# A change to a kernel

A Trainium2 kernel in raw Bass. Each change is traced through the code before it is run; then its result is given, and at the end why.

## The inputs

From the reference program:

~~~python
kernel_name = 'mk_hybrid_d2_jaxref_r8_9ff8ad'
~~~

The reference program's inputs, by name, type and shape:

~~~text
L0_attn_a_x: float32 [8, 512, 128]
L0_attn_a_proj: float32 [16, 8, 32]
L0_attn_a_w_qkv: float32 [384, 128]
L0_attn_a_w_out: float32 [128, 128]
L0_attn_a_b_out: float32 [128]
L0_attn_a_gamma: float32 [128]
L0_attn_a_beta: float32 [128]
L0_attn_a_w1: float32 [512, 128]
L0_attn_a_b1: float32 [512]
L0_attn_a_w2: float32 [128, 512]
L0_attn_a_b2: float32 [128]
L0_attn_b_qkv_w: float32 [384, 128]
L0_attn_b_qkv_b: float32 [384]
L0_attn_b_proj_w: float32 [128, 128]
L0_attn_b_proj_b: float32 [128]
L0_ffn_prototypes: float32 [32, 128]
L0_ffn_B: float32 [32, 16, 128]
L0_ffn_A: float32 [32, 128, 16]
L0_ffn_bias: float32 [32, 128]
L0_ffn_temp: float32 []
L1_attn_a_W_in: float32 [128, 416]
L1_attn_a_conv_k: float32 [4, 1, 160]
L1_attn_a_theta: float32 [1, 1, 32, 4, 8]
L1_attn_a_decay_slopes: float32 [28]
L1_attn_a_anchor_slopes: float32 [4]
L1_attn_a_score_scale: float32 [32]
L1_attn_a_W_re: float32 [4, 4]
L1_attn_a_W_im: float32 [4, 4]
L1_attn_a_norm_scale: float32 [8]
L1_attn_a_W_out: float32 [128, 128]
L1_attn_b_w_qkv: float32 [128, 3072]
L1_attn_b_w_o: float32 [1024, 128]
L1_attn_b_log_p: float32 [16, 1, 1]
L1_attn_b_log_a: float32 [16, 1, 1]
L1_attn_b_w1: float32 [32, 32]
L1_attn_b_b1: float32 [32]
L1_attn_b_w2: float32 [32, 16]
L1_attn_b_b2: float32 [16]
L1_ffn_W: float32 [128, 128]
L1_ffn_b: float32 [128]
L1_ffn_lora_down: float32 [4, 100]
L1_ffn_lora_up: float32 [50, 4]
L1_ffn_down_aux: float32 [100, 128]
L1_ffn_up_aux: float32 [128, 50]
~~~

## The kernel

This version passes the check below. Parts that the changes do not touch are left out, as marked.

~~~python
from contextlib import ExitStack
import numpy as np
import concourse.bass as bass
from concourse import mybir
F32 = mybir.dt.float32
BF16 = mybir.dt.bfloat16
U32 = mybir.dt.uint32
ALU = mybir.AluOpType
ACT = mybir.ActivationFunctionType
AX = mybir.AxisListType
P = 128
D = 128
T = 512
TT = T // P
EPS_LN = 1e-5
A_HEADS, A_F = 16, 32
A_HD = D // A_HEADS
A_FEATS = A_HEADS * A_F
A_HIDDEN = 4 * D
EPS_ATTN = 1e-8
N_EXPERT, RANK = 32, 16
B_HEADS = 16
B_HD = D // B_HEADS
QUARTER = P // 4
B_SCALE = float(1.0 / np.sqrt(B_HD))
C_K, C_KQ, C_ANCHOR, C_M, C_TAPS = 32, 4, 4, 8, 4
C_H = D // C_K
# ... lines 28 to 31 left out
E_HEADS, E_HD = 16, 64
E_CH = 2 * E_HEADS
QROWS = P // E_HEADS
STEP = 32
TABLE = T + STEP
# ... lines 37 to 42 stand in the diff
    "f": [("f_proto", N_EXPERT), ("f_down", N_EXPERT * RANK), ("f_up", 4 * D), ("f_bias", D), ("f_temp", 1),
          ("expert_no", N_EXPERT), ("f_spread", N_EXPERT * RANK)],
    "b": [("b_q", D), ("b_qrot", D), ("b_k", D), ("b_krot", D), ("b_v", D), ("b_bias", 4), ("b_out", D),
          ("b_cos", T), ("b_sin", T)],
    "c": [("c_key", D), ("c_decay", D), ("c_taps_key", C_TAPS), ("c_taps_decay", C_TAPS), ("c_score_scale", 1),
          ("softplus_in", 3), ("c_theta", C_CHUNKS * P), ("c_qre", C_KQ * P), ("c_qim", C_KQ * P),
          ("c_out", D),
# ... lines 50 to 58 left out
E_PROJ = 5 * E_HEADS * E_HD
def build(nc, x, w_a, w_f, w_b, w_c, w_d, w_e, w_proj, rows, out, last=8):
# ... lines 61 to 63 left out
    with ctx:
# ... lines 65 to 67 left out
        def sem(name):
            return ctx.enter_context(nc.semaphore(name))
        W, weight_tiles = {}, {}
        ARENA = 4096 * 2 + 8192
        arena = sb("arena", ARENA)
        for g, parts in PARTS.items():
            tile = weight_tiles[g] = arena[:, ARENA - WIDTH[g]:] if g == "d" else sb(f"weights_{g}", WIDTH[g])
            at = 0
# ... lines 76 to 78 left out
        row_tile = sb("rows", ROW_WIDTH, parts=1)
        R, at = {}, 0
# ... lines 81 to 83 left out
        ident = W["identity"]
# ... lines 85 to 88 left out
        f_negtinv = sb("f_minus_inverse_temperature", 1)
# ... lines 90 to 97 left out
        X = sb("x", (TT, D))
        XN = sb("x_normed", (TT, D))
        XT = sb("x_normed_feature", T)
        stats = sb("bn_stats", (TT, 6))
        mv = sb("mean_var", (TT, 2))
        varp = sb("var_plus_eps", TT)
        rstd = sb("rstd", TT)
        v_aug = sb("a_values_and_one", (TT, D + 1))
        V = sb("e_values", (TT, E_HEADS, E_HD))
# ... lines 107 to 109 left out
        FREG = sb("mixed_scores", (GROUPS, T))
        proj = FREG[:, :, :].rearrange("p g j -> p (g j)")[:, 0:E_PROJ]
        def carve():
            at = [0]
            def take(*shape):
                n = int(np.prod(shape))
                v = arena[:, at[0]:at[0] + n]
                at[0] += n
                assert at[0] <= ARENA
# ... lines 119 to 123 left out
            return take
# ... lines 125 to 131 stand in the diff
        f_w, f_gate, f_gateT, f_h, f_sq = t(8, TT), t(2 * TT, N_EXPERT), t(T), t(4, T), t(TT, D)
        f_near = t(TT, 2)
        t = carve()
# ... lines 135 to 141 stand in the diff
        b_maxparts, b_maxT = t(24).bitcast(BF16), t(2, P // 2).bitcast(BF16)
        t = carve()
        c_z, c_conv, c_pw, c_inv, c_y = t(2, T + 4), t(2, T), t(T), t(T), t(T)
# ... lines 145 to 148 left out
        QT, KT, S = t(8, T), t(8, T), t(E_HEADS, T)
        REGIONS = [v.rearrange("p a b -> p (a b)") for v in (S, FREG)]
# ... lines 151 to 153 left out
        PS = ctx.enter_context(nc.psum_tensor("banks", [P, 8, 512], F32))
        rows_loaded = sem("rows_loaded")
        w_loaded = {g: sem(f"w_{g}_loaded") for g in PARTS}
        sequence_go = sem("sequence_go")
        x_loaded = sem("x_loaded")
        out_stored = sem("out_stored")
        setup_act = sem("setup_act")
        setup_dve = sem("setup_dve")
        setup_pe = sem("setup_pe")
        setup_pool = sem("setup_pool")
        cleared = []
        def seq_sem(name):
            cleared.append(sem(name))
            return cleared[-1]
# ... lines 168 to 172 left out
        ln_rstd = seq_sem("ln_rstd")
        tr_in = seq_sem("tr_in")
# ... lines 175 to 184 stand in the diff
        f_diff, f_e2, f_gated = seq_sem("f_diff"), seq_sem("f_e2"), seq_sem("f_gated")
        f_gT, f_gTs, f_hp, f_hs, f_gh = seq_sem("f_gT"), seq_sem("f_gTs"), seq_sem("f_hp"), seq_sem("f_hs"), seq_sem("f_gh")
        b_proj, b_vs = seq_sem("b_proj"), seq_sem("b_vs")
# ... lines 188 to 194 stand in the diff
        c_zp, c_zs, c_cv, c_lp, c_pws = seq_sem("c_zp"), seq_sem("c_zs"), seq_sem("c_cv"), seq_sem("c_lp"), seq_sem("c_pws")
# ... lines 196 to 207 left out
        e_tp, e_ptc, e_pv, e_div = seq_sem("e_tp"), seq_sem("e_ptc"), seq_sem("e_pv"), seq_sem("e_div")
# ... lines 209 to 214 stand in the diff
            return T - 1 - (P * ib + QROWS * g)
# ... lines 216 to 219 left out
        def probs_T(ib):
            return REGIONS[ib % 2].rearrange("p (jb i h) -> p jb i h", jb=TT, h=E_HEADS)
        def mixed(ib, g, lo, hi):
            at = T * (4 * (3 - g // 4) + g % 4)
# ... lines 224 to 229 stand in the diff
            def load_x(b):
                sp.dma_start(x_in, x[bass.ds(b, 1)].rearrange("o (t p) d -> p (o t) d", p=P)).then_inc(x_loaded, 16)
            def sequence(b, load_next):
# ... lines 233 to 246 stand in the diff
                            at = 64 * a + B_ROWS
                            sp.dma_start(b_qs[at:at + 3, :, P * ib:P * (ib + 1)],
                                         b_maxT[24 * a:24 * a + 24, ib % 2, :]).then_inc(b_mrows[ib % 2], 16)
                if last >= 7:
                    for ib in range(TT):
                        sp.wait_ge(e_evac, 16 * (ib + 1))
                        for g in range(GROUPS):
                            if g == 4 and ib == 0:
                                sp.wait_ge(e_vp, 8)
                            if g == 4 and ib:
                                sp.wait_ge(e_pv, 2 * ib)
# ... lines 258 to 290 left out
        def _(pool):
            def settle(ins):
                pool_count[0] += 1
                ins.then_inc(pool_step, 1)
                pool.wait_ge(pool_step, pool_count[0])
# ... lines 296 to 302 left out
            def ln(k):
                pool.wait_ge(ln_var, k + 1)
                nc.gpsimd.tensor_tensor(rstd[:, :], varp[:, :], neg_half, ALU.pow).then_inc(ln_rstd, 1)
            def mixture(k, ln_no):
                ln(ln_no)
                pool.wait_ge(f_d2, k + 1)
                d = f_near.rearrange("p t e -> p (t e)")
                nc.gpsimd.tensor_tensor(d, d, const[:, 6:7].to_broadcast([P, TT * 2]), ALU.pow).then_inc(f_dist, 1)
            with pool.Fori(0, B) as b:
                pool_count[0] = 0
                for k in range(3):
                    ln(k)
                if last >= 2:
                    mixture(0, 3)
                if last >= 3:
                    ln(4)
                    pool.wait_ge(tr_in, 4 * TT)
# ... lines 320 to 327 stand in the diff
                    ln(6)
                    for c in range(C_CHUNKS):
# ... lines 330 to 332 left out
                        nc.gpsimd.tensor_tensor(c_pr[:, i, :], c_qr[:, kq, :], c_nr[:, i, :], ALU.mult).then_inc(c_weighted, 1)
                        pool.wait_ge(c_scan, 2 * c + 2)
                        pool.wait_ge(c_qs, 2 * (c // 2) + 2)
                        nc.gpsimd.tensor_tensor(c_pi[:, i, :], c_qi[:, kq, :], c_ni[:, i, :], ALU.mult).then_inc(c_weighted, 1)
                if last >= 6:
                    ln(7)
                if last >= 7:
                    pool.drain().then_inc(front_done, 1)
                    ln(8)
                    for n in range(16):
                        pool.wait_ge(e_rope, n + 1)
                        dst = QT if n % 2 == 0 else KT
# ... lines 345 to 369 left out
        def _(act):
            A = nc.scalar.activation
            act_count = [0]
            def settle(ins):
                act_count[0] += 1
                ins.then_inc(act_step, 1)
                act.wait_ge(act_step, act_count[0])
# ... lines 377 to 392 left out
            A(tmp[0:50, 1, 0:P], PS[0:50, 2, 0:P], ACT.Copy).then_inc(setup_act, 1)
            def feature_layout(k):
                for half in range(2):
                    cols = slice(T // 2 * half, T // 2 * (half + 1))
                    act.wait_ge(tr_psum, TT * k + TT // 2 * (half + 1))
                    A(XT[:, cols], PS[:, 7 - 2 * half, cols], ACT.Copy).then_inc(xT_ready, 1)
            def linear_attention():
                feature_layout(0)
                act.wait_ge(a_proj, 1)
                A(a_qT, PS[:, 0, :], ACT.Copy).then_inc(a_qk, 1)
                act.wait_ge(a_proj, 2)
                A(a_kT, PS[:, 1, :], ACT.Copy).then_inc(a_qk, 1)
# ... lines 405 to 410 stand in the diff
                    A(a_hT[:, c, :], PS[:, c, :], ACT.Gelu, bias=W["a_b1"][:, c:c + 1]).then_inc(a_gelu, 1)
            def mixture(k, tr):
                for tt in range(TT):
                    act.wait_ge(tr_in, TT * tr + tt + 1)
# ... lines 415 to 424 stand in the diff
                feature_layout(3)
                act.wait_ge(b_proj, 3)
                A(b_val[:, :, :, 0:B_HD], PS[:, 4, :].rearrange("p (t h d) -> p t h d", t=TT, h=B_HEADS),
                  ACT.Copy).then_inc(b_vs, 1)
                def maxima_rows(ib):
                    act.wait_ge(b_mT, ib + 1)
                    if ib >= 2:
# ... lines 432 to 438 stand in the diff
                maxima_rows(0)
                for n in range(64):
# ... lines 441 to 452 stand in the diff
            def phase_memory():
                feature_layout(5)
                for j in range(2):
                    act.wait_ge(c_zp, j + 1)
                    A(c_z[:, j, 0:3], const[:, 0:3], ACT.Copy, scale=0.0).then_inc(c_zs, 1)
                    A(c_z[:, j, 3:3 + T], PS[:, j, :], ACT.Copy).then_inc(c_zs, 1)
                act.wait_ge(c_lp, 1)
                A(c_pw, c_pw, ACT.Exp).then_inc(c_pws, 1)
                def rounded(c):
# ... lines 462 to 464 left out
                    A(c_rr[:, c % 2, :], PS[:, c % 2, :], ACT.Copy, bias=MAGIC).then_inc(c_mag, 1)
# ... lines 466 to 543 left out
        def _(dve):
            V_ = nc.vector
            count = [0]
            def settle(ins):
                count[0] += 1
                ins.then_inc(dve_step, 1)
                dve.wait_ge(dve_step, count[0])
            done = [0]
# ... lines 552 to 580 left out
            setup(V_.tensor_copy(ident_bf, ident))
            dve.wait_ge(setup_act, 4)
            setup(V_.tensor_scalar(e_kerple, e_kerple, small[:, 10:11], -1.0, ALU.mult, ALU.mult))
            KERPLE_READY = done[0]
            setup(V_.scalar_tensor_tensor(e_bias_table, e_kerple, W["e_b2"], e_bias_table, ALU.add, ALU.add))
            for half in range(2):
                dve.wait_ge(setup_pe, 5 + half)
# ... lines 588 to 602 stand in the diff
                                           ALU.subtract, ALU.mult)
# ... lines 604 to 624 stand in the diff
                feats = [a_qf[:, c, :] for c in range(4)] + [a_kf[:, c, :] for c in range(4)]
                for n in range(9):
# ... lines 627 to 631 left out
                    if n >= 1:
                        m = n - 1
                        dve.wait_ge(a_exp, m + 1)
                        V_.scalar_tensor_tensor(feats[m], PS[:, 3 + m % 3, :], 0.0, tmp[:, m % 2, :],
                                                ALU.max, ALU.add).then_inc(a_feat, 1)
                mask = W["a_kv_mask"].rearrange("p (c n) -> p c n", c=4)
# ... lines 638 to 664 stand in the diff
                    ins = V_.tensor_scalar(f_d[:, tt, :], f_p2[:, :], f_xx[:, tt:tt + 1], None, ALU.add)
                settle(ins)
                settle(V_.scalar_tensor_tensor(f_d, PS[:, 0, 0:TT * N_EXPERT].rearrange("p (t e) -> p t e", t=TT), 2.0,
                                               f_d, ALU.mult, ALU.subtract))
                settle(V_.tensor_scalar(f_d, f_d, 0.0, None, ALU.min))
# ... lines 670 to 672 left out
                V_.tensor_scalar(f_near, f_top[:, :, 0:2], -1.0, None, ALU.mult).then_inc(f_d2, 1)
# ... lines 674 to 695 left out
            def causal_attention():
# ... lines 697 to 714 left out
                def max_parts(ib):
# ... lines 716 to 720 left out
                    parts = b_maxparts.rearrange("p (a s b) -> p a s b", a=2, s=3)
# ... lines 722 to 793 left out
            def mixed_attention():
# ... lines 795 to 802 left out
                for ib in range(TT):
                    def hidden(n):
                        g = n % GROUPS
                        w, at = width(ib, g), table_at(ib, g)
# ... lines 807 to 830 left out
                    def divide(gq):
                        for g in range(4 * gq, 4 * gq + 4, 2):
                            dve.wait_ge(e_exp, GROUPS * ib + g + 2)
                            settle(V_.reciprocal(e_rs[:, g:g + 2], e_sum[:, g:g + 2]))
                            for k in (g, g + 1):
                                f = mixed(ib, k, 0, width(ib, k))
                                V_.tensor_scalar(f, f, e_rs[:, k:k + 1], None, ALU.mult).then_inc(e_div, 1)
                    divide(0)
                    for k in range(3 * (ib + 1)):
                        gq, jb = k // (ib + 1), k % (ib + 1)
                        if jb == 0:
                            divide(gq + 1)
                        dve.wait_ge(e_tp, first + k + 1)
                        V_.tensor_copy(probs_T(ib)[:, jb, 32 * gq:32 * gq + 32, :].rearrange("p i h -> p (i h)"),
# ... lines 845 to 851 stand in the diff
                linear_attention(b)
                if last >= 2:
                    mixture(0, 3, 3)
                if last >= 3:
                    causal_attention()
# ... lines 857 to 873 left out
        def _(pe):
# ... lines 875 to 895 left out
            def tok(t, tt):
                return t[:, P * tt:P * (tt + 1)]
            def linear_attention():
# ... lines 899 to 906 left out
                for n in range(8):
# ... lines 908 to 911 left out
                    bank = PS[:, 3 + n % 3, :]
# ... lines 913 to 919 left out
                for c in range(4):
                    at = (c % 2) * (D + 1)
                    for tt in range(TT):
                        ins = mm(PS[:, c // 2, at:at + D + 1], a_kf[:, tt, P * c:P * (c + 1)], v_aug[:, tt, :],
# ... lines 924 to 939 stand in the diff
                    mm(PS[:, c, :], W["a_w1"][:, P * c:P * (c + 1)], XT[:, :], start=True, stop=True).then_inc(a_h, 1)
# ... lines 941 to 951 stand in the diff
                for tt in range(TT):
                    d = PS[:, 0, N_EXPERT * tt:N_EXPERT * (tt + 1)]
# ... lines 954 to 962 stand in the diff
                ins.then_inc(f_gT, 1)
                pe.wait_ge(f_gTs, k + 1)
                pe.wait_ge(f_hs, 4 * (k + 1))
                gT = f_gateT[0:N_EXPERT, :]
                for c in range(4):
                    mm(PS[:, 2 + c, :], W["f_spread"][0:N_EXPERT, P * c:P * (c + 1)], gT, start=True, stop=True).then_inc(f_spread_up, 1)
# ... lines 969 to 979 stand in the diff
                for j, name in enumerate(("b_q", "b_qrot", "b_k", "b_krot")):
                    ins = mm(PS[:, j, :], W[name], XT[:, :], start=True, stop=True)
                    if j % 2 == 1:
                        ins.then_inc(b_proj, 1)
                for tt in range(TT):
                    v = PS[:, 4, D * tt:D * (tt + 1)]
                    mm(v, tok(XT, tt), W["b_v"], start=True, stop=False)
                    ins = mm(v, R["ones"], R["b_bv"], start=False, stop=True)
                ins.then_inc(b_proj, 1)
                def scores(ib, h):
                    n, at, blk = 16 * ib + h, 64 * (h % 2), h // 2
                    if n >= 3:
                        pe.wait_ge(b_max, n - 2)
                    mm(PS[:, n % 3, 0:P * (ib + 1)], b_qs[at:at + B_ROWS, blk, P * ib:P * (ib + 1)],
                       b_ks[at:at + B_ROWS, blk, 0:P * (ib + 1)], start=True, stop=False)
                    mm(PS[:, n % 3, P * ib:P * (ib + 1)], ident_bf, causal_mask, start=False, stop=True).then_inc(b_sc, 1)
                def maxima_T(ib):
                    pe.wait_ge(b_mparts, ib + 1)
                    if ib:
                        pe.wait_ge(b_mTs, ib)
                    nc.tensor.transpose(PS[:, 3, :].bitcast(BF16)[0:48, 0:P], b_maxparts, ident_bf).then_inc(b_mT, 1)
                def scores_T(n):
                    ib, h = n // 16, n % 16
                    at, blk = 64 * (h % 2), h // 2
                    rows = slice(at, at + B_ROWS + 3)
                    if n >= 2:
                        pe.wait_ge(b_exp, n - 1)
                    for jb in range(ib + 1):
# ... lines 1008 to 1022 stand in the diff
                    for g in range(4):
# ... lines 1024 to 1030 stand in the diff
                    scores(1, h)
                    if h == 3:
                        maxima_T(0)
                for n in range(64):
                    ib, h = n // 16, n % 16
# ... lines 1036 to 1050 stand in the diff
                    ins = nc.tensor.transpose(PS[:, 4, P * ib:P * (ib + 1)], b_o[:, ib, :], ident)
# ... lines 1052 to 1061 stand in the diff
                for j, name in enumerate(("c_key", "c_decay")):
                    mm(PS[:, j, :], W[name], XT[:, :], start=True, stop=True).then_inc(c_zp, 1)
# ... lines 1064 to 1071 left out
                for c in range(C_CHUNKS):
# ... lines 1073 to 1079 left out
                    if c % 2 == 0:
# ... lines 1081 to 1083 left out
                        mm(PS[:, 4, :], W["c_qre"][:, P * kq:P * (kq + 1)], XT[:, :], start=True, stop=True)
                        mm(PS[:, 5, :], W["c_qim"][:, P * kq:P * (kq + 1)], XT[:, :], start=True, stop=True).then_inc(c_query, 1)
                    if c >= 1:
                        gather(c - 1)
# ... lines 1088 to 1095 stand in the diff
                mm(PS[:, 6, :], w, c_pr[:, c % 2, :], start=c == 0, stop=False)
                mm(PS[:, 6, :], w, c_pi[:, c % 2, :], start=False, stop=c == C_CHUNKS - 1).then_inc(c_sum, 1)
            def adapted_linear(tr):
# ... lines 1099 to 1108 stand in the diff
                pe.wait_ge(e_w, 16)
                n_ch = E_HEADS * E_HD
                for n in range(16):
                    at = 2 * n_ch * (n % 2) + P * (n // 2)
# ... lines 1113 to 1116 left out
                    mm(PS[:, k + 1, :], proj[:, at + n_ch:at + n_ch + P], XT[:, :], start=True, stop=True).then_inc(e_qk, 1)
# ... lines 1118 to 1126 left out
                def scores(ib):
                    w = P * (ib + 1)
                    for h in range(E_HEADS):
# ... lines 1130 to 1132 left out
                        at = 64 * (h % 2)
# ... lines 1134 to 1139 left out
                for ib in range(TT):
                    def mix(n):
                        g = n % GROUPS
                        pe.wait_ge(e_dma[g // 4], 64 * (ib + 1))
                        if g == 0 and ib:
                            pe.wait_ge(e_x, ib)
# ... lines 1146 to 1155 stand in the diff
                        n = GROUPS * ib + g
# ... lines 1157 to 1161 left out
                        for half in range(2):
                            at = 64 * half
# ... lines 1164 to 1169 left out
                    for k in range(4 * (ib + 1)):
                        gq, jb = k // (ib + 1), k % (ib + 1)
# ... lines 1172 to 1197 left out
            with pe.Fori(0, B) as b:
                linear_attention()
                if last >= 2:
                    mixture(0, 2)
                if last >= 3:
                    causal_attention()
                if last >= 4:
                    mixture(1, 4)
                if last >= 5:
                    phase_memory()
# ... lines 1208 to 1223 left out
    return np.ascontiguousarray(np.concatenate(got, axis=1), dtype=np.float32)
def _layout(i):
# ... lines 1226 to 1238 left out
    out["w_a"] = _pack("a", dict(
        a_qkv=g["L0_attn_a_w_qkv"].T, a_features=feats, a_out=g["L0_attn_a_w_out"].T, a_w1=g["L0_attn_a_w1"].T,
        a_w2=g["L0_attn_a_w2"].T.reshape(4, P, D).transpose(1, 0, 2), a_gamma=rep(g["L0_attn_a_gamma"]),
        a_beta=rep(g["L0_attn_a_beta"]), a_b1=g["L0_attn_a_b1"].reshape(4, P).T, identity=eye, a_kv_mask=kv_mask))
    spread = np.zeros((N_EXPERT, N_EXPERT * RANK), f4)
# ... lines 1244 to 1271 left out
    for c in range(C_CHUNKS):
        row = (4 * c + k4) * C_H + hh
# ... lines 1274 to 1289 left out
        c_out=g["L1_attn_a_W_out"], c_steps=steps, c_spread=c_spread, c_gather=c_gather))
# ... lines 1291 to 1299 left out
        half, i4 = i // 4, i % 4
        rows_, cols_ = slice(E_HEADS * i, E_HEADS * (i + 1)), slice(E_CH * i4, E_CH * (i4 + 1))
# ... lines 1302 to 1313 left out
    rows = dict(ones=np.ones(P, f4), a_bo=g["L0_attn_a_b_out"], a_b2=g["L0_attn_a_b2"], b_bv=bias[2 * D:],
                b_bo=g["L0_attn_b_proj_b"], d_b=g["L1_ffn_b"])
# ... lines 1316 to 1331 left out
~~~

## The check

Each version is built for the chip and then run in the instruction-level simulator with its race detector on. The run must end, and the outputs must be finite and agree with the reference within bounds. A version can fail by a data race, a semaphore race, a deadlock, NaN or inf, wrong values, a read of memory that it has not written, or a refusal by the build. The simulator fills memory that was never written with NaN and refuses most reads of bytes that still belong to an earlier tile.

## Change 1, to the kernel above

~~~diff
--- before.py
+++ after.py
@@ -37,6 +37,7 @@
 GROUPS = P // QROWS
 E_SCALE = 1.0 / 8.0
 MASKED = -1e30
+TWO_BF16_ONES = float(np.array([0x3F803F80], np.uint32).view(np.float32)[0])
 PARTS = {
     "a": [("a_qkv", 3 * D), ("a_features", A_FEATS), ("a_out", D), ("a_w1", A_HIDDEN), ("a_w2", A_HIDDEN),
           ("a_gamma", D), ("a_beta", D), ("a_b1", 4), ("identity", P), ("a_kv_mask", 4 * P)],
@@ -125,7 +126,8 @@
         x_in = V[:, :, :, :].rearrange("p t h d -> p (t h d)")[:, 0:TT * D].rearrange("p (t d) -> p t d", t=TT)
         t = carve()
         a_qT, a_kT, a_qf, a_kf = t(T), t(T), t(4, T), t(TT, A_FEATS)
-        a_kvbd, a_zbd, a_attn, a_z = t(4, P), t(4, P), t(T), t(T)
+        a_kvz = t(4, D + A_HEADS)
+        a_token, a_z, a_attn = t(TT, D), t(TT, A_HEADS), t(T)
         a_r, a_hT, a_y = t(TT, D), t(4, T), t(TT, D)
         t = carve()
         f_xx, f_d, f_top, f_idx, f_idxf = t(TT), t(TT, N_EXPERT), t(TT, 8), t(TT, 8), t(TT, 8)
@@ -135,7 +137,7 @@
         b_q, b_k, b_rest = t(T), t(T), t(T)
         b_parts = t(2 * 3, T // 2).bitcast(BF16)
         b_qs, b_ks = t(8, T // 2).bitcast(BF16), t(8, T // 2).bitcast(BF16)
-        b_pT, b_rs, b_o, b_oT = t(4, T), t(16), t(TT, D), t(T)
+        b_pT, b_rs, b_o, b_oT = t(8, T), t(16), t(TT, D), t(T)
         b_val = t(TT * B_HEADS, QUARTER).rearrange("p (t h) d -> p t h d", t=TT)
         b_of = t(T)
         b_negmax, b_maxrest = t(16), t(16)
@@ -175,10 +177,12 @@
         tr_psum = seq_sem("tr_psum")
         xT_ready = seq_sem("xT_ready")
         y_psum = seq_sem("y_psum")
+        x_shifted = seq_sem("x_shifted")
         x_done = seq_sem("x_done")
         a_proj, a_qk, a_v = seq_sem("a_proj"), seq_sem("a_qk"), seq_sem("a_v")
         a_fpre, a_neg, a_exp, a_feat = seq_sem("a_fpre"), seq_sem("a_neg"), seq_sem("a_exp"), seq_sem("a_feat")
         a_kv, a_masked, a_att, a_attn_ready = seq_sem("a_kv"), seq_sem("a_masked"), seq_sem("a_att"), seq_sem("a_attn")
+        a_normed, a_attn_T = seq_sem("a_normed"), seq_sem("a_attn_T")
         a_h, a_gelu = seq_sem("a_h"), seq_sem("a_gelu")
         f_xp, f_xxd, f_d2, f_dist = seq_sem("f_xp"), seq_sem("f_xxd"), seq_sem("f_d2"), seq_sem("f_dist")
         f_spread_up = seq_sem("f_spread_up")
@@ -188,7 +192,7 @@
         b_split, b_ones, b_mparts, b_mT, b_mTs = (seq_sem(n) for n in ("b_split", "b_ones", "b_mparts", "b_mT", "b_mTs"))
         b_mrows = [seq_sem("b_mrows0"), seq_sem("b_mrows1")]
         b_st = seq_sem("b_st")
-        b_spread = seq_sem("b_spread")
+        b_spread = [seq_sem("b_spread_sync"), seq_sem("b_spread_pool")]
         b_sc, b_max, b_exp = seq_sem("b_sc"), seq_sem("b_max"), seq_sem("b_exp")
         b_of_ready, b_oq = seq_sem("b_of_ready"), seq_sem("b_oq")
         b_pv, b_od, b_ot, b_ots = seq_sem("b_pv"), seq_sem("b_od"), seq_sem("b_ot"), seq_sem("b_ots")
@@ -209,6 +213,10 @@
         e_ots, e_y, e_x = seq_sem("e_ots"), seq_sem("e_y"), seq_sem("e_x")
         front_done = seq_sem("front_done")
         cleared_early = [s for s in cleared if s.name[:2] in ("a_", "f_", "b_", "c_")]
+        def y_tile(tt):
+            return PS[:, 6 - 2 * (tt // 2), D * (tt % 2):D * (tt % 2 + 1)]
+        def y_half(half):
+            return PS[:, 6 - 2 * half, 0:2 * D].rearrange("p (t d) -> p t d", t=2)
         def width(ib, g):
             return P * ib + STEP * (g // 4 + 1)
         def table_at(ib, g):
@@ -224,6 +232,13 @@
             return REGIONS[(ib + 1) % 2][:, at + lo:at + hi]
         Q_PARTS, K_PARTS = (0, 0, 1, 0, 2, 1), (0, 1, 0, 2, 0, 1)
         B_ROWS = len(Q_PARTS) * B_HD
+        SPREAD = [(which, part, prod) for which, parts in enumerate((Q_PARTS, K_PARTS))
+                  for part in range(3) for prod in range(6) if parts[prod] == part]
+        POOL_SPREADS = 8
+        def spread(eng, a, which, part, prod):
+            at = 64 * a + B_HD * prod
+            dst = (b_qs, b_ks)[which]
+            return eng.dma_start(dst[at:at + B_HD, :, :], b_parts[64 * a:64 * a + 64, 3 * which + part, :])
         block = ctx.enter_context(nc.Block())
         @block.sync
         def _(sp):
@@ -233,14 +248,11 @@
                 sp.dma_start(proj, w_proj[:, :]).then_inc(e_w, 16)
                 if last >= 3:
                     sp.wait_ge(b_ones, 2)
-                    for which, (parts, dst) in enumerate(((Q_PARTS, b_qs), (K_PARTS, b_ks))):
-                        for part in range(3):
-                            sp.wait_ge(b_split, 3 * which + part + 1)
-                            for prod in range(6):
-                                for a in range(2):
-                                    if parts[prod] == part:
-                                        at = 64 * a + B_HD * prod
-                                        sp.dma_start(dst[at:at + B_HD, :, :], b_parts[64 * a:64 * a + 64, 3 * which + part, :]).then_inc(b_spread, 16)
+                    for n, (which, part, prod) in enumerate(SPREAD):
+                        sp.wait_ge(b_split, 3 * which + part + 1)
+                        spread(sp, 0, which, part, prod).then_inc(b_spread[0], 16)
+                        if n >= POOL_SPREADS:
+                            spread(sp, 1, which, part, prod).then_inc(b_spread[0], 16)
                     for ib in range(TT):
                         sp.wait_ge(b_mTs, ib + 1)
                         for a in range(2):
@@ -320,8 +332,13 @@
                     nc.gpsimd.memset(b_val[:, :, :, B_HD + 1:], 0.0)
                     nc.gpsimd.memset(b_val[:, :, :, B_HD:B_HD + 1], 1.0).then_inc(b_ones, 1)
                     pool.wait_ge(b_ones, 1)
-                    nc.gpsimd.memset(b_ks[32:64, :, :], 1.0)
-                    nc.gpsimd.memset(b_ks[96:128, :, :], 1.0).then_inc(b_ones, 1)
+                    pairs = b_ks.rearrange("p b t -> p (b t)").bitcast(F32)
+                    nc.gpsimd.memset(pairs[32:64, :], TWO_BF16_ONES)
+                    nc.gpsimd.memset(pairs[96:128, :], TWO_BF16_ONES).then_inc(b_ones, 1)
+                    pool.wait_ge(b_ones, 2)
+                    for which, part, prod in SPREAD[:POOL_SPREADS]:
+                        pool.wait_ge(b_split, 3 * which + part + 1)
+                        spread(pool, 1, which, part, prod).then_inc(b_spread[1], 16)
                 if last >= 4:
                     mixture(1, 5)
                 if last >= 5:
@@ -405,6 +422,9 @@
                 for n in range(8):
                     act.wait_ge(a_neg, n + 1)
                     A(tmp[:, n % 2, :], tmp[:, n % 2, :], ACT.Exp).then_inc(a_exp, 1)
+                for half in range(2):
+                    act.wait_ge(a_attn_T, half + 1)
+                    A(a_attn[:, 2 * P * half:2 * P * (half + 1)], PS[:, half, 0:2 * P], ACT.Copy).then_inc(a_attn_ready, 1)
                 feature_layout(1)
                 for c in range(4):
                     act.wait_ge(a_h, c + 1)
@@ -415,10 +435,11 @@
                     A(f_sq[:, tt, :], XN[:, tt, :], ACT.Square, accum_out=f_xx[:, tt:tt + 1]).then_inc(f_xxd, 1)
                 feature_layout(tr)
                 for c in range(4):
+                    if c == 2:
+                        act.wait_ge(f_diff, k + 1)
+                        A(f_w[:, 1, :], f_w[:, 0, :], ACT.Exp, scale=f_negtinv[:, 0:1]).then_inc(f_e2, 1)
                     act.wait_ge(f_hp, 4 * k + c + 1)
-                    A(f_h[:, c, :], PS[:, 2 + c % 2, :], ACT.Copy).then_inc(f_hs, 1)
-                act.wait_ge(f_diff, k + 1)
-                A(f_w[:, 1, :], f_w[:, 0, :], ACT.Exp, scale=f_negtinv[:, 0:1]).then_inc(f_e2, 1)
+                    A(f_h[:, c, :], PS[:, 2 + c, :], ACT.Copy).then_inc(f_hs, 1)
                 act.wait_ge(f_gT, k + 1)
                 A(f_gateT[0:N_EXPERT, :], PS[0:N_EXPERT, 1, :], ACT.Copy).then_inc(f_gTs, 1)
             def causal_attention():
@@ -432,7 +453,7 @@
                         act.wait_ge(b_mrows[ib % 2], 32)
                     A(b_maxT[0:48, ib % 2, :], PS[:, 3, :].bitcast(BF16)[0:48, 0:P], ACT.Copy).then_inc(b_mTs, 1)
                 def outputs_to_sbuf(ib):
-                    act.wait_ge(b_pv, 16 * (ib + 1))
+                    act.wait_ge(b_pv, 4 * (ib + 1))
                     if ib:
                         act.wait_ge(b_oq, ib)
                     A(b_of, PS[:, 6 + ib % 2, :], ACT.Copy).then_inc(b_of_ready, 1)
@@ -441,12 +462,12 @@
                     w = P * (n // 16 + 1)
                     if n % 16 == 8 and n // 16 + 1 < TT:
                         maxima_rows(n // 16 + 1)
-                    if n % 16 == 2 and n > 16:
+                    if n % 16 == 3 and n > 16:
                         outputs_to_sbuf(n // 16 - 1)
                     act.wait_ge(b_st, n + 1)
-                    if n >= 4:
-                        act.wait_ge(b_pv, n - 3)
-                    A(b_pT[:, n % 4, 0:w], PS[:, 4 + n % 2, 0:w], ACT.Exp, scale=B_SCALE).then_inc(b_exp, 1)
+                    if n >= 8 and n % 4 == 0:
+                        act.wait_ge(b_pv, n // 4 - 1)
+                    A(b_pT[:, n % 8, 0:w], PS[:, 4 + n % 2, 0:w], ACT.Exp, scale=B_SCALE).then_inc(b_exp, 1)
                 outputs_to_sbuf(TT - 1)
                 act.wait_ge(b_ot, 1)
                 A(b_oT, PS[:, 4, :], ACT.Copy).then_inc(b_ots, 1)
@@ -588,15 +609,15 @@
                 setup(V_.tensor_scalar(e_hidden_table[:, half, 0:512], PS[:, 4 + half, :], W["e_b1"], None, ALU.add))
                 setup(V_.tensor_scalar(e_hidden_table[:, half, 512:TABLE], PS[:, 6 + half, 0:STEP], W["e_b1"], None, ALU.add))
             assert KERPLE_READY == SETUP_KERPLE and done[0] == SETUP_DVE
-            def ln_stats(k, src):
-                for tt in range(TT):
-                    ins = V_.bn_stats(stats[:, tt, :], src[:, tt, :])
-                settle(ins)
+            def ln_stats(k, src, have_stats=False):
+                if not have_stats:
+                    for tt in range(TT):
+                        ins = V_.bn_stats(stats[:, tt, :], src[:, tt, :])
+                    settle(ins)
                 for tt in range(TT):
                     ins = V_.bn_aggr(mv[:, tt, :], stats[:, tt, :])
                 settle(ins)
                 V_.tensor_scalar(varp[:, :], mv[:, :, 1], EPS_LN, None, ALU.add).then_inc(ln_var, 1)
-                dve.wait_ge(ln_rstd, k + 1)
             def normalise(dst, src, done=None):
                 for tt in range(TT):
                     ins = V_.tensor_scalar(dst[:, tt, :], src[:, tt, :], mv[:, tt, 0:1], rstd[:, tt:tt + 1],
@@ -604,21 +625,27 @@
                     if done is not None:
                         ins.then_inc(done, 1)
                 return ins
-            def layer_norm(k, src=X):
-                ln_stats(k, src)
+            def layer_norm(k, src=X, have_stats=True):
+                ln_stats(k, src, have_stats)
+                dve.wait_ge(ln_rstd, k + 1)
                 normalise(XN, src, tr_in)
-            def add_y(y_no):
-                dve.wait_ge(y_psum, y_no)
-                settle(V_.tensor_tensor(X[:, :, :], PS[:, 6, :].rearrange("p (t d) -> p t d", t=TT), X[:, :, :], ALU.add))
-            def scaled_and_shifted(buf):
-                for name, op in (("a_gamma", ALU.mult), ("a_beta", ALU.add)):
-                    row = W[name].unsqueeze(1).to_broadcast([P, TT, D])
-                    ins = V_.tensor_tensor(buf, buf, row, op)
-                    if name == "a_gamma":
-                        settle(ins)
-                return ins
+            def add_y(y_no, dst=X, src=X):
+                for half in range(2):
+                    tiles = slice(2 * half, 2 * half + 2)
+                    dve.wait_ge(y_psum, 2 * (y_no - 1) + half + 1)
+                    settle(V_.tensor_tensor(dst[:, tiles, :], y_half(half), src[:, tiles, :], ALU.add))
+                    for tt in range(2 * half, 2 * half + 2):
+                        ins = V_.bn_stats(stats[:, tt, :], dst[:, tt, :])
+                settle(ins)
+            def scaled_norm(k, dst, src, shift, done):
+                for tt in range(TT):
+                    ins = V_.scalar_tensor_tensor(src[:, tt, :], src[:, tt, :], mv[:, tt, 0:1], W["a_gamma"], ALU.subtract, ALU.mult)
+                settle(ins)
+                dve.wait_ge(ln_rstd, k + 1)
+                for tt in range(TT):
+                    V_.scalar_tensor_tensor(dst[:, tt, :], src[:, tt, :], rstd[:, tt:tt + 1], shift(tt), ALU.mult, ALU.add).then_inc(done, 1)
             def linear_attention(b):
-                layer_norm(0, x_in)
+                layer_norm(0, x_in, have_stats=False)
                 dve.wait_ge(tr_in, TT)
                 dve.wait_ge(a_proj, 3)
                 V_.tensor_copy(v_aug[:, :, 0:D], PS[:, 2, :].rearrange("p (t d) -> p t d", t=TT)).then_inc(a_v, 1)
@@ -638,27 +665,30 @@
                 for c in range(4):
                     dve.wait_ge(a_kv, 2 * (c // 2) + 2)
                     at = (c % 2) * (D + 1)
-                    V_.tensor_tensor(a_kvbd[:, c, :], PS[:, c // 2, at:at + D], mask[:, c, :], ALU.mult).then_inc(a_masked, 1)
-                    V_.tensor_scalar(a_zbd[:, c, :], mask[:, c, :], PS[:, c // 2, at + D:at + D + 1], None, ALU.mult).then_inc(a_masked, 1)
-                dve.wait_ge(a_att, 2)
-                settle(V_.tensor_scalar(a_z, PS[:, 3, :], EPS_ATTN, None, ALU.add))
-                settle(V_.reciprocal(a_z, a_z))
-                V_.tensor_tensor(a_attn, PS[:, 2, :], a_z, ALU.mult).then_inc(a_attn_ready, 1)
-                dve.wait_ge(y_psum, 1)
-                settle(V_.tensor_tensor(a_r, PS[:, 6, :].rearrange("p (t d) -> p t d", t=TT), XN[:, :, :], ALU.add))
-                ln_stats(1, a_r)
-                settle(normalise(a_r, a_r))
-                scaled_and_shifted(a_r).then_inc(tr_in, TT)
+                    V_.tensor_tensor(a_kvz[:, c, 0:D], PS[:, c // 2, at:at + D], mask[:, c, :], ALU.mult).then_inc(a_masked, 1)
+                    V_.tensor_scalar(a_kvz[:, c, D:], mask[:, c, 0:D:A_HD], PS[:, c // 2, at + D:at + D + 1], None, ALU.mult).then_inc(a_masked, 1)
+                for half in range(2):
+                    tiles = slice(2 * half, 2 * half + 2)
+                    dve.wait_ge(a_att, half + 1)
+                    at = PS[:, 2 + half, 0:2 * (D + A_HEADS)].rearrange("p (t n) -> p t n", t=2)
+                    settle(V_.tensor_scalar(a_z[:, tiles, :], at[:, :, D:], EPS_ATTN, None, ALU.add))
+                    settle(V_.reciprocal(a_z[:, tiles, :], a_z[:, tiles, :]))
+                    V_.tensor_tensor(a_token[:, tiles, :].rearrange("p t (h d) -> p t h d", d=A_HD),
+                                     at[:, :, 0:D].rearrange("p t (h d) -> p t h d", d=A_HD),
+                                     a_z[:, tiles, :].unsqueeze(3).to_broadcast([P, 2, A_HEADS, A_HD]), ALU.mult).then_inc(a_normed, 1)
+                add_y(1, a_r, XN)
+                ln_stats(1, a_r, have_stats=True)
+                scaled_norm(1, a_r, a_r, lambda tt: W["a_beta"], tr_in)
                 dve.wait_ge(tr_in, 2 * TT)
-                dve.wait_ge(y_psum, 2)
-                settle(V_.tensor_tensor(a_y, PS[:, 6, :].rearrange("p (t d) -> p t d", t=TT), a_r, ALU.add))
-                ln_stats(2, a_y)
-                settle(normalise(a_y, a_y))
-                settle(scaled_and_shifted(a_y))
                 dve.wait_ge(out_stored, b * 16 + 1)
-                settle(V_.tensor_tensor(X[:, :, :], x_in, a_y, ALU.add))
+                V_.tensor_tensor(X[:, :, :], x_in, W["a_beta"].unsqueeze(1).to_broadcast([P, TT, D]), ALU.add).then_inc(x_shifted, 1)
+                add_y(2, a_y, a_r)
+                ln_stats(2, a_y, have_stats=True)
+                dve.wait_ge(x_shifted, 1)
+                scaled_norm(2, X, a_y, lambda tt: X[:, tt, :], x_shifted)
+                dve.wait_ge(x_shifted, TT + 1)
             def mixture(k, ln_no, y_no):
-                layer_norm(ln_no)
+                layer_norm(ln_no, have_stats=ln_no > 3)
                 dve.wait_ge(f_xp, k + 1)
                 dve.wait_ge(f_xxd, 4 * (k + 1))
                 for tt in range(TT):
@@ -845,7 +875,9 @@
                                        PS[:, 2 + k % 4, :]).then_inc(e_ptc, 1)
                     dve.wait_ge(e_y, ib + 1)
                     V_.tensor_tensor(X[:, ib, :], PS[:, 7, 0:D], X[:, ib, :], ALU.add).then_inc(e_x, 1)
-                dve.wait_ge(e_x, TT)
+                    dve.wait_ge(e_x, ib + 1)
+                    ins = V_.bn_stats(stats[:, ib, :], X[:, ib, :])
+                settle(ins)
             with dve.Fori(0, B) as b:
                 count[0] = 0
                 dve.wait_ge(x_loaded, b * 16 + 16)
@@ -924,16 +956,25 @@
                                  start=tt == 0, stop=tt == TT - 1)
                     ins.then_inc(a_kv, 1)
                 pe.wait_ge(a_masked, 8)
-                for bank, w in ((2, a_kvbd), (3, a_zbd)):
+                for tt in range(TT):
                     for c in range(4):
-                        ins = mm(PS[:, bank, :], w[:, c, :], a_qf[:, c, :], start=c == 0, stop=c == 3)
-                    ins.then_inc(a_att, 1)
-                pe.wait_ge(a_attn_ready, 1)
-                for tt in range(TT):
-                    y = PS[:, 6, D * tt:D * (tt + 1)]
+                        at = (D + A_HEADS) * (tt % 2)
+                        ins = mm(PS[:, 2 + tt // 2, at:at + D + A_HEADS], tok(a_qf[:, c, :], tt), a_kvz[:, c, :],
+                                 start=c == 0, stop=c == 3)
+                    if tt % 2:
+                        ins.then_inc(a_att, 1)
+                for half in range(2):
+                    pe.wait_ge(a_normed, half + 1)
+                    for tt in range(2 * half, 2 * half + 2):
+                        ins = nc.tensor.transpose(PS[:, half, P * (tt % 2):P * (tt % 2 + 1)], a_token[:, tt, :], ident)
+                    ins.then_inc(a_attn_T, 1)
+                pe.wait_ge(a_attn_ready, 2)
+                for tt in range(TT):
+                    y = y_tile(tt)
                     mm(y, tok(a_attn, tt), W["a_out"], start=True, stop=False)
                     ins = mm(y, R["ones"], R["a_bo"], start=False, stop=True)
-                ins.then_inc(y_psum, 1)
+                    if tt % 2:
+                        ins.then_inc(y_psum, 1)
                 feature_layout(1, a_r)
                 pe.wait_ge(xT_ready, 4)
                 for c in range(4):
@@ -941,11 +982,12 @@
                 pe.wait_ge(a_gelu, 4)
                 w2 = W["a_w2"].rearrange("p (c d) -> p c d", c=4)
                 for tt in range(TT):
-                    y = PS[:, 6, D * tt:D * (tt + 1)]
+                    y = y_tile(tt)
                     for c in range(4):
                         mm(y, tok(a_hT[:, c, :], tt), w2[:, c, :], start=c == 0, stop=False)
                     ins = mm(y, R["ones"], R["a_b2"], start=False, stop=True)
-                ins.then_inc(y_psum, 1)
+                    if tt % 2:
+                        ins.then_inc(y_psum, 1)
             def mixture(k, tr):
                 feature_layout(tr, XN)
                 pe.wait_ge(xT_ready, 2 * (tr + 1))
@@ -954,9 +996,7 @@
                     ins = mm(d, tok(XT, tt), W["f_proto"], start=True, stop=True)
                 ins.then_inc(f_xp, 1)
                 for c in range(4):
-                    if c >= 2:
-                        pe.wait_ge(f_hs, 4 * k + c - 1)
-                    mm(PS[:, 2 + c % 2, :], W["f_down"][:, P * c:P * (c + 1)], XT[:, :], start=True, stop=True).then_inc(f_hp, 1)
+                    mm(PS[:, 2 + c, :], W["f_down"][:, P * c:P * (c + 1)], XT[:, :], start=True, stop=True).then_inc(f_hp, 1)
                 pe.wait_ge(f_gated, k + 1)
                 for tt in range(TT):
                     ins = nc.tensor.transpose(PS[0:N_EXPERT, 1, P * tt:P * (tt + 1)], f_gate[:, tt, :], ident)
@@ -969,11 +1009,12 @@
                 pe.wait_ge(f_gh, 4 * (k + 1))
                 up = W["f_up"].rearrange("p (c d) -> p c d", c=4)
                 for tt in range(TT):
-                    y = PS[:, 6, D * tt:D * (tt + 1)]
+                    y = y_tile(tt)
                     for c in range(4):
                         mm(y, tok(f_h[:, c, :], tt), up[:, c, :], start=c == 0, stop=False)
                     ins = mm(y, gT[:, P * tt:P * (tt + 1)], W["f_bias"][0:N_EXPERT, :], start=False, stop=True)
-                ins.then_inc(y_psum, 1)
+                    if tt % 2:
+                        ins.then_inc(y_psum, 1)
             def causal_attention():
                 feature_layout(3, XN)
                 pe.wait_ge(xT_ready, 8)
@@ -1008,15 +1049,16 @@
                         ins = mm(PS[:, 4 + n % 2, P * jb:P * (jb + 1)], b_ks[rows, blk, P * jb:P * (jb + 1)],
                                  b_qs[rows, blk, P * ib:P * (ib + 1)], start=True, stop=jb < ib)
                     mm(PS[:, 4 + n % 2, P * ib:P * (ib + 1)], ident_bf, causal_mask_T, start=False, stop=True).then_inc(b_st, 1)
-                def times_v(n):
-                    ib, h = n // 16, n % 16
-                    pe.wait_ge(b_exp, n + 1)
-                    if h == 0 and ib >= 2:
+                def times_v(quad):
+                    ib, g = quad // 4, quad % 4
+                    pe.wait_ge(b_exp, 4 * quad + 4)
+                    if g == 0 and ib >= 2:
                         pe.wait_ge(b_od, ib - 1)
-                    at, g = QUARTER * (h % 4), h // 4
-                    o = PS[at:at + QUARTER, 6 + ib % 2, P * g:P * (g + 1)]
                     for jb in range(ib + 1):
-                        ins = mm(o, b_val[:, jb, h, :], b_pT[:, n % 4, P * jb:P * (jb + 1)], start=jb == 0, stop=jb == ib)
+                        for k in range(4):
+                            ins = mm(PS[QUARTER * k:QUARTER * (k + 1), 6 + ib % 2, P * g:P * (g + 1)],
+                                     b_val[:, jb, 4 * g + k, :], b_pT[:, 4 * (quad % 2) + k, P * jb:P * (jb + 1)],
+                                     start=jb == 0, stop=jb == ib)
                     ins.then_inc(b_pv, 1)
                 def outputs_T(ib):
                     pe.wait_ge(b_of_ready, ib + 1)
@@ -1024,7 +1066,8 @@
                         ins = nc.tensor.transpose(PS[:, 6 + ib % 2, P * g:P * (g + 1)], b_of[:, P * g:P * (g + 1)], ident)
                     ins.then_inc(b_oq, 1)
                 pe.wait_ge(b_vs, 1)
-                pe.wait_ge(b_spread, 24 * 16)
+                pe.wait_ge(b_spread[0], (24 - POOL_SPREADS) * 16)
+                pe.wait_ge(b_spread[1], POOL_SPREADS * 16)
                 for h in range(16):
                     scores(0, h)
                 for h in range(16):
@@ -1036,15 +1079,15 @@
                     if h == 0:
                         pe.wait_ge(b_mrows[ib % 2], 32 * (ib // 2 + 1))
                     scores_T(n)
-                    if n:
-                        times_v(n - 1)
+                    if n % 4 == 1 and n > 4:
+                        times_v(n // 4 - 1)
                     if ib + 2 < TT:
                         scores(ib + 2, h)
                     if h == 3 and ib + 1 < TT:
                         maxima_T(ib + 1)
-                    if h == 4 and ib:
+                    if h == 5 and ib:
                         outputs_T(ib - 1)
-                times_v(63)
+                times_v(15)
                 outputs_T(TT - 1)
                 pe.wait_ge(b_od, TT)
                 for ib in range(TT):
@@ -1052,10 +1095,11 @@
                 ins.then_inc(b_ot, 1)
                 pe.wait_ge(b_ots, 1)
                 for tt in range(TT):
-                    y = PS[:, 6, D * tt:D * (tt + 1)]
+                    y = y_tile(tt)
                     mm(y, tok(b_oT, tt), W["b_out"], start=True, stop=False)
                     ins = mm(y, R["ones"], R["b_bo"], start=False, stop=True)
-                ins.then_inc(y_psum, 1)
+                    if tt % 2:
+                        ins.then_inc(y_psum, 1)
             def phase_memory():
                 feature_layout(5, XN)
                 pe.wait_ge(xT_ready, 12)
@@ -1088,8 +1132,9 @@
                 gather(C_CHUNKS - 1)
                 pe.wait_ge(c_silu, 1)
                 for tt in range(TT):
-                    ins = mm(PS[:, 6, D * tt:D * (tt + 1)], tok(c_y, tt), W["c_out"], start=True, stop=True)
-                ins.then_inc(y_psum, 1)
+                    ins = mm(y_tile(tt), tok(c_y, tt), W["c_out"], start=True, stop=True)
+                    if tt % 2:
+                        ins.then_inc(y_psum, 1)
             def gather(c):
                 pe.wait_ge(c_weighted, 2 * c + 2)
                 w = W["c_gather"][:, P * c:P * (c + 1)]
@@ -1099,10 +1144,11 @@
                 feature_layout(tr, XN)
                 pe.wait_ge(xT_ready, 2 * (tr + 1))
                 for tt in range(TT):
-                    y = PS[:, 6, D * tt:D * (tt + 1)]
+                    y = y_tile(tt)
                     mm(y, tok(XT, tt), d_weight[:, :], start=True, stop=False)
                     ins = mm(y, R["ones"], R["d_b"], start=False, stop=True)
-                ins.then_inc(y_psum, 1)
+                    if tt % 2:
+                        ins.then_inc(y_psum, 1)
             def mixed_attention():
                 feature_layout(7, XN)
                 pe.wait_ge(xT_ready, 16)
@@ -1146,10 +1192,8 @@
                         if n >= 2:
                             pe.wait_ge(e_hadd, n - 1)
                         for half in range(2):
-                            rows_ = slice(64 * half, 64 * half + 64)
-                            ins = mm(PS[:, 2 + 2 * (n % 2) + half, 0:width(ib, g)],
-                                     W["e_mix_scores"][rows_, P * half:P * (half + 1)],
-                                     mixed(ib, g, 0, width(ib, g))[rows_, :], start=True, stop=True)
+                            ins = mm(PS[:, 2 + 2 * (n % 2) + half, 0:width(ib, g)], W["e_mix_scores"][:, P * half:P * (half + 1)],
+                                     mixed(ib, g, 0, width(ib, g)), start=True, stop=True)
                         ins.then_inc(e_m1, 1)
                     mix(GROUPS * ib)
                     for g in range(GROUPS):
~~~

### Trace

1. Hunks in order.
- Constant `TWO_BF16_ONES`.
- Arena: `a_kvz` and `a_token` replace `a_kvbd` and `a_zbd`, and `a_z` shrinks; `b_pT` goes from 4 to 8 slots.
- Semaphores: `x_shifted`, `a_normed`, `a_attn_T` are new; `b_spread` becomes a pair.
- `y_tile`/`y_half`: y lies in bank 6 (tiles 0, 1) and bank 4 (tiles 2, 3).
- The `SPREAD` list is shared by sync and Pool; the Pool memset is done as fp32.
- ACT: `a_attn` copies; `f_e2` moved up; `f_h` from four banks; `b_pv` counted per quad.
- DVE: statistics inside `add_y`, `scaled_norm`, per-token normalisation, statistics in mixed attention.
- PE: token-major attention, transposes, y halves, quads in `times_v`, full-K `mix`.

2. Arena space. Phase b in fp32 words: 1536 (q, k, rest) + 1536 (parts) + 4096 (qs, ks) + 4096 (`b_pT`) + 16 + 512 + 512 + 2048 (`b_val`) + 512 + 32 + 24 + 128 = 15048. `ARENA` is 16384, so `assert at[0] <= ARENA` holds. Phase a shrinks: 576 + 512 + 64 + 512 replaces 2048. The "d" weights share the arena tail, but S with QT and KT already covers all 16384 words in each sequence.

3. Linear attention shapes. `a_kvz[:, c, 0:D]` takes the masked kv; `mask[:, c, 0:D:A_HD]` gives 16 columns, one per head of 8. Each token tile produces 144 columns. Two tiles take 288 fp32 of one bank, under 512. Do the two start flags in a bank clash? Tile 0's four matmuls end before tile 1's first, so a cleared bit meets no open group. `a_att` reaches 1 after tile 1 and 2 after tile 3, matching `wait_ge(a_att, half + 1)`.

4. Bank reuse there. The transposes write banks 0 and 1, which held kv. `pe.wait_ge(a_masked, 8)` follows all DVE reads of those banks. While DVE reads bank 3 for half 1, PE writes bank 0. ACT copies bank `half` after `a_attn_T`, on columns 0:256 for two 128-column transposes. The later `a_h` matmuls write banks 0 to 3: banks 0 and 1 are released by `a_attn_ready` 2, banks 2 and 3 by `a_normed` 2, both waited on PE.

5. Is the normalising `tensor_tensor` legal? Its one PSUM tensor input is `at`; `a_z` is in SBUF with a stride-0 broadcast to [P, 2, 16, 8]. The Trainium skill's PSUM page allows a VectorE instruction at most one PSUM tensor input, so this stands. The output `a_token` is fp32 SBUF. Both `a_z` steps are settled first.

6. y counts. Every y site now gives two increments: y 1 gives 1, 2; y 2 gives 3, 4; y 3 gives 5, 6. `add_y` waits `2 * (y_no - 1) + half + 1`, which agrees. DVE reads bank 6 while PE fills bank 4. Who used bank 4 before each y?
- Phase a: features, consumed before kv.
- Mixture: spread results, behind `f_gh`.
- Causal: `b_oT` source, behind `b_ots`.
- Memory: queries, behind `c_weighted`, itself behind `c_qs`.
- Adapted, first call (y 7): only the previous y, read before its normalisation.

7. Statistics. `layer_norm` defaults to `have_stats=True`, ln 0 passes False and ln 3 gets `ln_no > 3` = False, since X there comes from `scaled_norm`. Lns 4 to 8 follow an `add_y`; mixed attention now fills `stats[:, ib, :]` after `wait_ge(e_x, ib + 1)` and settles the last. The calls for lns 4, 6, 7 and 8 stand in left-out lines. In `add_y` the sum is settled before `bn_stats` reads it.

8. `scaled_norm`: (src − mean)·gamma settled, then `·rstd + shift`, equal to the old formula. The removed wait on `ln_rstd` from `ln_stats` reappears in `layer_norm` and `scaled_norm`, ahead of both rstd reads. Does Pool overwrite rstd early? For ln 2, `ln_var` follows `wait_ge(tr_in, 2 * TT)`, which follows the ln 1 reads. `tr_in` still rises 4 to 8. `x_shifted` goes 1, then 5; the shift is waited before X is read, and 5 before ln 3 reads X. The `out_stored` wait still precedes the first write of X.

9. Mixture. `f_hp` writes banks 2 to 5 with no `f_hs` wait. Bank 5 was a transpose bank, copied before `xT_ready`. The spread matmuls reuse 2 to 5 only after `f_hs` 4(k+1). ACT now waits `f_diff` before copying c = 2; can that cycle? f_diff needs `f_xp`, which PE signals earlier, and PE issues all four `f_hp` without waiting for ACT. No cycle appears.

10. Spreads. Q order gives parts 0 (prods 0, 1, 3), 1 (2, 5), 2 (4); K begins 0 (0, 2). The first 8 entries need `b_split` up to 4. Sync issues 12 + 4 = 16, Pool 8; PE waits 16·16 and 8·16, one semaphore per issuer. Rows 96:112 are both memset and spread, and sync, which issues those spreads, waits `b_ones` 2 between. The fp32 pattern 0x3F803F80 writes two bf16 ones, on 2048 words per partition, as `b_ks` has 4096 bf16. Pool delays only its own later ln 5, which needs causal attention anyway.

11. Quads. ACT slot n % 8; PE reads `4 * (quad % 2) + k`, the same slots. At n = 8 ACT waits `b_pv` 1; PE issues quad 0 at n = 5 needing `b_exp` 4. At n = 60 it waits 14; quad 13 is issued at n = 57 needing 56, already required by `scores_T(57)`. `times_v(15)` ends it. Four accumulations are open at once: do their start flags clear each other? Each has its own 32 partitions, and the Trainium skill's PSUM page says zero regions are per bank and quadrant, so they are independent.

12. Output timing. ACT at n = 19 waits `b_pv` 4; quad 3 is issued at PE n = 17 after `b_exp` 16, which ACT has passed. PE's `outputs_T(0)` at n = 21 waits for that copy, and quad 4 writes bank 7, not 6. Quad 8 at n = 37 waits `b_od` 1. DVE's place for the division is in left-out lines: PE passes `scores(3, 5)` needing `b_max` 51 before the transpose, so an unseen early `b_oq` wait there could matter. Nothing printed shows one.

13. `mix` with K = 128. All 128 partitions at these columns were already read by the two old halves behind the same `e_dma` wait, so nothing unwritten enters. The value depends on zeros of `e_mix_scores` off each half's 64 rows. Packing places rows 16i by `half, i4 = i // 4, i % 4`; the fill is left out, while columns were already split by `P * half`, consistent with a zero-filled 2P-wide block.

14. Weighing: no printed line gives a fault. The riskiest new access is the four-way interleaved accumulation in banks 6 and 7 with `b_pT` slot reuse, closed by distinct quadrants and `act.wait_ge(b_pv, n // 4 - 1)`. Remaining doubt lies in the unseen DVE order and the weight fill. The forecast is a pass.

Verdict before the run: it passes the check (chance of passing: 82 in 100).

### Result

The version failed with a semaphore race.

~~~text
SemaphoreRace: Pool (I-646) drains, which waits for semaphore $165 b_spread_pool to reach 256, the software DGE's count for the DMAs it queued on it, but the semaphore is at 128 after being decremented or cleared without a dma_reset: on hardware Pool is still waiting (dma_reset the semaphore before clearing it).
~~~

## Trying a fix

The message says that Pool's drain expects `b_spread_pool` at 256, the software DGE's count, while it stands at 128. Pool queues `POOL_SPREADS` = 8 DMAs of 16 per sequence, so 128. The change creates their semaphore with `seq_sem("b_spread_pool")`, which appends it to `cleared` and, by its name, to `cleared_early`. It is zeroed once in each sequence, likely in a left-out line, but the DGE's count goes on: the second sequence brings 128 + 128 = 256 against 0 + 128. That `seq_sem` call set the fault off. Step 10 counted one sequence only. A repair must keep both counts equal. Leaving the semaphore uncleared does so and keeps the spreads on Pool, without touching the left-out clear; PE must then wait for a total that grows with `b`. `b_spread_sync` belongs to the sync queue and stays as it is.

~~~diff
--- before.py
+++ after.py
@@ -164,4 +164,5 @@
         setup_pe = sem("setup_pe")
         setup_pool = sem("setup_pool")
+        b_spread_pool = sem("b_spread_pool")
         cleared = []
         def seq_sem(name):
@@ -193,5 +194,5 @@
         b_mrows = [seq_sem("b_mrows0"), seq_sem("b_mrows1")]
         b_st = seq_sem("b_st")
-        b_spread = [seq_sem("b_spread_sync"), seq_sem("b_spread_pool")]
+        b_spread = [seq_sem("b_spread_sync"), b_spread_pool]
         b_sc, b_max, b_exp = seq_sem("b_sc"), seq_sem("b_max"), seq_sem("b_exp")
         b_of_ready, b_oq = seq_sem("b_of_ready"), seq_sem("b_oq")
@@ -1016,5 +1017,5 @@
                     if tt % 2:
                         ins.then_inc(y_psum, 1)
-            def causal_attention():
+            def causal_attention(b):
                 feature_layout(3, XN)
                 pe.wait_ge(xT_ready, 8)
@@ -1068,5 +1069,5 @@
                 pe.wait_ge(b_vs, 1)
                 pe.wait_ge(b_spread[0], (24 - POOL_SPREADS) * 16)
-                pe.wait_ge(b_spread[1], POOL_SPREADS * 16)
+                pe.wait_ge(b_spread[1], b * (POOL_SPREADS * 16) + POOL_SPREADS * 16)
                 for h in range(16):
                     scores(0, h)
@@ -1245,5 +1246,5 @@
                     mixture(0, 2)
                 if last >= 3:
-                    causal_attention()
+                    causal_attention(b)
                 if last >= 4:
                     mixture(1, 4)
~~~

The semaphore now climbs 128 per sequence, as the software DGE's count does, so the drain finds 128, then 256. PE waits for 128 at b = 0 and 256 at b = 1; later spreads follow `b_split` of their own sequence, after the earlier wait. The number of semaphores is unchanged. The new risks are the register-valued wait on PE, of the form that DVE uses for `x_loaded`, and a fault later in the run that this one hid. A pass is more likely than not. Chance of passing: 77 in 100.

The patched version passed the check.

The run confirms the cure in the simulator; the patched version was not run on a chip. `b_spread_pool` keeps counting with Pool's queue, and the spreads stay on Pool, so no part of the change is given up. PE's wait is for the same DMAs as before, in a running total. Where the semaphore was cleared remains a guess at left-out lines, as the try says. No other printed line shows this slip.

## Why change 1 failed

The rule comes from the message: a semaphore that counts software-DGE DMAs needs a `dma_reset` before it is cleared, if a later Pool drain waits for the software DGE's count on it. The Trainium skill's DMA page asks for a dedicated semaphore, waited on in multiples of 16. Before the change all spreads went out from `sp`, so the software DGE kept no count on the cleared `b_spread`. By the message Pool would hang on a chip; not run.

The trace in hindsight. Step 10 went wrong. Its "Sync issues 12 + 4 = 16, Pool 8; PE waits 16·16 and 8·16, one semaphore per issuer" is right for one sequence. It took a semaphore counted by Pool's DMAs for one that can be cleared per sequence like any other, and left out the second trip of `with pool.Fori(0, B) as b:`.

The printed code gave the cue: eight spreads move from `sp` to Pool, `seq_sem` appends to `cleared`, `cleared_early` picks "b_" names, and `pool.drain()` follows the spreads. Step 10 did not look at that drain. The message does not say which printed or left-out line I-646 comes from.

Step 14's "no printed line gives a fault" fell with step 10: the `b_spread` line brings it in. The interleaved accumulation, which step 14 called the riskiest access, was not the fault; the patched version keeps it and passes.

To carry over. When a change puts DMAs on Pool's queue inside a loop, check whether their completion semaphore is cleared each trip, and run the second trip with the queued count carried over. By this message, such a semaphore must keep counting, or be given a `dma_reset` before the clear.
